# A change to a kernel

A Trainium2 kernel in raw Bass. Each change is traced through the code before it is run; then its result is given, and at the end why.

## The inputs

The reference program's inputs, by name, type and shape:

~~~text
x: float32 [2048, 256]
adj: float32 [2048, 2048]
L0_gnn_wq0: float32 [256, 256]
L0_gnn_bq0: float32 [256]
L0_gnn_wk0: float32 [256, 256]
L0_gnn_bk0: float32 [256]
L0_gnn_wv0: float32 [256, 256]
L0_gnn_bv0: float32 [256]
L0_gnn_wres: float32 [256, 256]
L0_gnn_bres: float32 [256]
L0_gnn_wq1: float32 [256, 256]
L0_gnn_bq1: float32 [256]
L0_gnn_wk1: float32 [256, 256]
L0_gnn_bk1: float32 [256]
L0_gnn_wv1: float32 [256, 256]
L0_gnn_bv1: float32 [256]
~~~

## The kernel

This version passes the check below.

~~~python
from contextlib import ExitStack
import concourse.bass as bass
from concourse import mybir
from concourse.alu_op_type import AluOpType as ALU
F32 = mybir.dt.float32
F32R = mybir.dt.float32r
ACT = mybir.ActivationFunctionType
AX = mybir.AxisListType
P = 128
N = 2048
D = 256
CC = D // P
TILES = N // P
PAIRS = TILES // 2
PAIR = 2 * P
BANK = 512
ROUNDS = N // BANK
BLOCKS = BANK // P
LAYERS = 2
DMA = 16
EPS = 1e-5
Q_SCALE = D ** -0.5
NEXT_WEIGHTS = {3: 0, 4: 1, 5: 2}
NEXT_EARLY = {TILES: (0, 1), TILES + 1: (2,), TILES + 2: (3, 4, 5, 6, 7)}
PARTS = ((0, 0), (1, 0), (0, 1))
WK, WQ, WV, WRES = range(4)
def two_layer_attention(nc, x, xT, adj, weights, cols, rows, ident_in, out):
    with ExitStack() as ctx:
        def sb(name, shape, dt=F32):
            return ctx.enter_context(nc.sbuf_tensor(name, shape, dt))
        def sem(name):
            return ctx.enter_context(nc.semaphore(name))
        x_t = sb("x_t", [P, CC, N])
        q_all = sb("q_all", [P, CC, N])
        k_hl = sb("k_hl", [P, 2, CC, N], F32R)
        v_hl = sb("v_hl", [P, 2, TILES * D], F32R)
        x1 = sb("x1", [P, TILES * D])
        w_hl = sb("w_hl", [P, 2, 4, CC, D], F32R)
        mixT = sb("mixT", [P, 2, 2, TILES, P], F32R)
        x_hl = sb("x_hl", [P, 2, 2, CC, PAIR], F32R)
        probs = sb("probs", [P, N])
        mix = sb("mix", [P, 2, N])
        ident = sb("ident", [P, P])
        q_hl = sb("q_hl", [P, 2, 2, CC, P], F32R)
        x_row = sb("x_row", [P, 2, D])
        y = sb("y", [P, 2, D])
        y_norm = sb("y_norm", [P, 2, D])
        b_col = sb("b_col", [P, LAYERS, 2, CC])
        bq_scaled = sb("bq_scaled", [P, LAYERS, CC])
        b_row = sb("b_row", [P, 3, D])
        chunk_max = sb("chunk_max", [P, 2, ROUNDS])
        neg_max = sb("neg_max", [P, 2])
        row_sum = sb("row_sum", [P, 2])
        inv_sum = sb("inv_sum", [P, 2])
        stats = sb("stats", [P, 2, 6])
        mean_var = sb("mean_var", [P, 2, 2])
        var_eps = sb("var_eps", [P, 2])
        inv_std = sb("inv_std", [P, 2])
        minus_half = sb("minus_half", [P, 1])
        eps = sb("eps", [P, 1])
        v_sum = [y, y_norm]
        w_raw = [[mix[:, 1, w * CC * D:(w + 1) * CC * D].rearrange("p (c n) -> p c n", c=CC) for w in range(4)],
                 [x_row[:], y_norm[:], x_row[:]]]
        psum = ctx.enter_context(nc.psum_tensor("psum", [P, 8, BANK], F32))
        scores_ps = psum[:, 0:ROUNDS, :]
        turned_ps = psum[:, ROUNDS:ROUNDS + 2, :]
        mixed_ps = psum[:, 6, 0:D]
        x1T_ps = psum[:, 7, 0:D]
        def early_ps(which, par):
            return psum[:, 2 * par + which, :]
        def late_ps(which, par):
            return psum[:, 4 + 2 * par + which, :]
        w_loaded = [sem(f"w_loaded{i}") for i in range(4)]
        b_loaded = sem("b_loaded")
        w_hi_done, w_lo_done = sem("w_hi_done"), sem("w_lo_done")
        bq_done = sem("bq_done")
        x_loaded = [sem(f"x_loaded{i}") for i in range(2)]
        x_hi_done, x_lo_done = sem("x_hi_done"), sem("x_lo_done")
        q_made, k_made, v_made, r_made = (sem(f"{n}_made") for n in "qkvr")
        q_kept, k_hi_kept = sem("q_kept"), sem("k_hi_kept")
        k_lo_kept, v_summed, r_kept = sem("k_lo_kept"), sem("v_summed"), sem("r_kept")
        v_hi_kept, v_lo_kept = sem("v_hi_kept"), sem("v_lo_kept")
        q_hi_ready, q_lo_ready = sem("q_hi_ready"), sem("q_lo_ready")
        scored = sem("scored")
        chunk_maxed, maxed = sem("chunk_maxed"), sem("maxed")
        exped = sem("exped")
        inverted = sem("inverted")
        adj_loaded = [sem(f"adj_loaded{i}") for i in range(2)]
        combined = sem("combined")
        turned = sem("turned")
        mix_hi, mix_lo = sem("mix_hi"), sem("mix_lo")
        mixed = sem("mixed")
        y_ready = sem("y_ready")
        x1_kept = sem("x1_kept")
        x1_turned = sem("x1_turned")
        x1T_kept = sem("x1T_kept")
        row_loaded = [sem(f"row_loaded{i}") for i in range(2)]
        x_added = sem("x_added")
        stats_made, moments_made = sem("stats_made"), sem("moments_made")
        eps_added, std_made = sem("eps_added"), sem("std_made")
        consts_made = sem("consts_made")
        normed = sem("normed")
        stored = [sem(f"stored{i}") for i in range(2)]
        block = ctx.enter_context(nc.Block())
        def on(t):
            return {"tile": t < TILES, "previous": 1 <= t <= TILES,
                    "second": 2 <= t <= TILES + 1, "third": 3 <= t <= TILES + 2,
                    "next": 1 <= t < TILES - 1}
        def over_steps(eng, step):
            for t in range(6):
                step(t, t % 2, on(t))
            with eng.Fori(3, TILES // 2 - 1) as i:
                for par in range(2):
                    step(i * 2 + par, par, on(6))
            for t in range(TILES - 2, TILES + 3):
                step(t, t % 2, on(t))
        @block.sync
        def _(sp):
            xT_v = xT.rearrange("(c p) n -> p c n", p=P)
            def load_weight(layer, w):
                sp.dma_start(w_raw[layer][w], weights[layer][w].rearrange("(c p) n -> p c n", p=P))\
                    .then_inc(w_loaded[w], DMA)
            def load_adj(layer, t):
                if layer or t:
                    sp.wait_ge(turned, (layer * TILES + t - 1) * ROUNDS) if layer else sp.wait_ge(w_lo_done, 4)
                sp.dma_start(mix[:, t], adj[t * P:(t + 1) * P, :]).then_inc(adj_loaded[t], DMA)
            load_weight(0, WK)
            sp.dma_start(x_t[:, :, 0:PAIR], xT_v[:, :, 0:PAIR]).then_inc(x_loaded[0], DMA)
            load_weight(0, WQ)
            sp.dma_start(x_t[:, :, PAIR:2 * PAIR], xT_v[:, :, PAIR:2 * PAIR]).then_inc(x_loaded[1], DMA)
            load_weight(0, WV)
            load_weight(0, WRES)
            with sp.Fori(1, PAIRS // 2) as i:
                for par in range(2):
                    cols_ = bass.ds((i * 2 + par) * PAIR, PAIR)
                    sp.wait_ge(x_loaded[par], i * DMA)
                    sp.dma_start(x_t[:, :, cols_], xT_v[:, :, cols_]).then_inc(x_loaded[par], DMA)
            for layer in range(LAYERS):
                load_adj(layer, 0)
                load_adj(layer, 1)
                with sp.Fori(1, TILES // 2) as i:
                    for par in range(2):
                        t = i * 2 + par
                        sp.wait_ge(turned, (t + (layer * TILES - 1)) * ROUNDS)
                        sp.dma_start(mix[:, par], adj[bass.ds(t * P, P), :])\
                            .then_inc(adj_loaded[par], DMA)
        @block.gpsimd
        def _(pool):
            pool.memset(minus_half[:], -0.5).then_inc(consts_made, 1)
            pool.memset(eps[:], EPS).then_inc(consts_made, 1)
            def keep_v_lo(layer):
                with pool.Fori(0, PAIRS // 2) as i:
                    for par in range(2):
                        p = i * 2 + par
                        pool.wait_ge(v_hi_kept, p + (layer * PAIRS + 1))
                        at = bass.ds(p * (2 * D), 2 * D)
                        pool.tensor_tensor(v_hl[:, 1, at], v_sum[par].rearrange("p h c -> p (h c)"),
                                           v_hl[:, 0, at].bitcast(F32), ALU.subtract).then_inc(v_lo_kept, 1)
            def keep_x1(t, par):
                pool.wait_ge(y_ready, t + 1)
                pool.tensor_copy(x1[:, bass.ds(t * D, D)], y[:, par]).then_inc(x1_kept, 1)
            def norm_step(t, par):
                pool.wait_ge(y_ready, t + (TILES + 1))
                if isinstance(t, int):
                    pool.wait_ge(row_loaded[par], DMA * (t // 2 + 1))
                else:
                    pool.wait_ge(row_loaded[par], (t + (2 - par)) * (DMA // 2))
                pool.tensor_tensor(y[:, par], y[:, par], x_row[:, par], ALU.add).then_inc(x_added, 1)
                pool.wait_ge(moments_made, t + 1)
                pool.tensor_tensor(var_eps[:, par:par + 1], mean_var[:, par, 1:2], eps[:], ALU.add)\
                    .then_inc(eps_added, 1)
                pool.wait_ge(eps_added, t + 1)
                pool.tensor_tensor(inv_std[:, par:par + 1], var_eps[:, par:par + 1], minus_half[:],
                                   ALU.pow).then_inc(std_made, 1)
            keep_v_lo(0)
            with pool.Fori(0, TILES // 2) as i:
                for par in range(2):
                    keep_x1(i * 2 + par, par)
            keep_v_lo(1)
            pool.wait_ge(consts_made, 2)
            with pool.Fori(0, TILES // 2) as i:
                for par in range(2):
                    norm_step(i * 2 + par, par)
        @block.scalar
        def _(act):
            act.dma_start(b_col[:], cols).then_inc(b_loaded, DMA)
            act.dma_start(ident[:], ident_in).then_inc(b_loaded, DMA)
            for i, b in enumerate(rows):
                act.dma_start(b_row[:, i], b.partition_broadcast(P)).then_inc(b_loaded, DMA)
            def load_next_weight(w):
                if w == WQ:
                    act.wait_ge(v_lo_kept, PAIRS)
                if w == WV:
                    act.wait_ge(w_lo_done, 4 + WK + 1)
                act.dma_start(w_raw[1][w], weights[1][w].rearrange("(c p) n -> p c n", p=P))\
                    .then_inc(w_loaded[w], DMA)
            def split_weight(layer, w):
                act.wait_ge(w_loaded[w], DMA * (layer + 1))
                nc.scalar.activation(w_hl[:, 0, w], w_raw[layer][w], ACT.Copy).then_inc(w_hi_done, 1)
            def split_x(layer, p, late):
                if p >= 2:
                    act.wait_ge(v_made if late else q_made, layer * PAIRS + p - 1)
                elif late:
                    act.wait_ge(q_made, layer * PAIRS + PAIRS - 1 + p)
                elif layer:
                    act.wait_ge(v_made, layer * PAIRS)
                if layer == 0:
                    act.wait_ge(x_loaded[p % 2], (p // 2 + 1) * DMA)
                else:
                    act.wait_ge(x1T_kept, 2 * p + 2)
                nc.scalar.activation(x_hl[:, p % 2, 0], x_t[:, :, p * PAIR:(p + 1) * PAIR], ACT.Copy)\
                    .then_inc(x_hi_done, 1)
            def keep_early(layer, p):
                m = layer * PAIRS + p
                at = slice(p * PAIR, (p + 1) * PAIR)
                act.wait_ge(k_made, m + 1)
                for cc in range(CC):
                    ins = nc.scalar.activation(k_hl[:, 0, cc, at], early_ps(WK, p % 2)[:, cc * PAIR:(cc + 1) * PAIR],
                                               ACT.Identity, bias=b_col[:, layer, 1, cc:cc + 1])
                ins.then_inc(k_hi_kept, 1)
                act.wait_ge(q_made, m + 1)
                for cc in range(CC):
                    ins = nc.scalar.activation(q_all[:, cc, at], early_ps(WQ, p % 2)[:, cc * PAIR:(cc + 1) * PAIR],
                                               ACT.Identity, bias=bq_scaled[:, layer, cc:cc + 1], scale=Q_SCALE)
                ins.then_inc(q_kept, 1)
            def keep_late(layer, p):
                act.wait_ge(v_summed, layer * PAIRS + p + 1)
                nc.scalar.activation(v_hl[:, 0, p * 2 * D:(p + 1) * 2 * D],
                                     v_sum[p % 2].rearrange("p h c -> p (h c)"), ACT.Copy)\
                    .then_inc(v_hi_kept, 1)
            def split_q(layer, t, par):
                n = t + layer * TILES
                if not isinstance(t, int) or n >= 2:
                    act.wait_ge(scored, (n - 1) * ROUNDS)
                nc.scalar.activation(q_hl[:, par, 0], q_all[:, :, bass.ds(t * P, P)], ACT.Copy)\
                    .then_inc(q_hi_ready, 1)
            def mix_hi_round(layer, t, par, j):
                n = t + layer * TILES
                act.wait_ge(turned, n * ROUNDS + (j + 1))
                if not isinstance(t, int) or n >= 2:
                    if j == 0:
                        act.wait_ge(mixed, n - 1)
                nc.scalar.activation(mixT[:, par, 0, BLOCKS * j:BLOCKS * (j + 1), :],
                                     turned_ps[:, j % 2, :].rearrange("p (k a) -> p k a", a=P),
                                     ACT.Copy).then_inc(mix_hi, 1)
            def late_half(layer, half):
                for p in range(half * PAIRS // 2, (half + 1) * PAIRS // 2):
                    keep_late(layer, p)
                    if p + 2 < PAIRS:
                        split_x(layer, p + 2, True)
            def step(layer, t, par, on):
                n = t + layer * TILES
                if layer == 1 and on["third"]:
                    if not isinstance(t, int) or t - 3 >= 2:
                        act.wait_ge(x_added, t - 4)
                    act.dma_start(x_row[:, 1 - par], x[bass.ds((t - 3) * P, P), :])\
                        .then_inc(row_loaded[1 - par], DMA)
                if layer == 1 and (not isinstance(t, int) or t >= 4):
                    store(t - 4, par)
                first = isinstance(t, int) and t < 2
                if layer == 0 and isinstance(t, int) and t == 2:
                    load_next_weight(WK)
                    load_next_weight(WQ)
                if layer == 0 and isinstance(t, int) and t == 4:
                    load_next_weight(WV)
                if on["previous"] and not first:
                    mix_hi_round(layer, t - 1, 1 - par, 0)
                if on["tile"]:
                    act.wait_ge(maxed, n + 1)
                    if not isinstance(t, int) or n >= 1:
                        act.wait_ge(combined, n * ROUNDS)
                    nc.scalar.activation(probs[:], scores_ps.rearrange("p j n -> p (j n)"), ACT.Exp,
                                         bias=neg_max[:, par:par + 1], scale=1.0,
                                         accum_out=row_sum[:, par:par + 1]).then_inc(exped, 1)
                if first:
                    late_half(layer, t)
                    if on["previous"]:
                        mix_hi_round(layer, t - 1, 1 - par, 0)
                if on["next"]:
                    split_q(layer, t + 1, 1 - par)
                if on["previous"]:
                    mix_hi_round(layer, t - 1, 1 - par, 1)
                if layer == 0 and on["third"]:
                    act.wait_ge(x1_turned, t - 2)
                    nc.scalar.activation(x_t[:, :, bass.ds((t - 3) * P, P)],
                                         x1T_ps.rearrange("p (c a) -> p c a", c=CC), ACT.Copy)\
                        .then_inc(x1T_kept, 1)
                if on["previous"]:
                    mix_hi_round(layer, t - 1, 1 - par, 2)
                    mix_hi_round(layer, t - 1, 1 - par, 3)
                if layer == 0 and isinstance(t, int) and t in NEXT_WEIGHTS:
                    split_weight(1, NEXT_WEIGHTS[t])
                if layer == 0 and isinstance(t, int) and t in NEXT_EARLY:
                    early(1, NEXT_EARLY[t])
            def store(t, par):
                act.wait_ge(normed, t + 1)
                act.dma_start(out[bass.ds(t * P, P), :], y_norm[:, par]).then_inc(stored[par], DMA)
            def early(layer, pairs):
                for p in pairs:
                    if p == 0:
                        split_x(layer, 0, False)
                        if layer == 0:
                            split_weight(0, WQ)
                        split_x(layer, 1, False)
                        if layer == 0:
                            split_weight(0, WV)
                            split_weight(0, WRES)
                            act.wait_ge(b_loaded, 5 * DMA)
                            act.wait_ge(bq_done, 1)
                    keep_early(layer, p)
                    if p + 2 < PAIRS:
                        split_x(layer, p + 2, False)
            split_weight(0, WK)
            early(0, range(PAIRS))
            for layer in range(LAYERS):
                for t in range(2):
                    split_q(layer, t, t)
                for p in range(2):
                    split_x(layer, p, True)
                over_steps(act, lambda t, par, on, layer=layer: step(layer, t, par, on))
            for t in range(TILES - 1, TILES):
                store(t, t % 2)
            for par in range(2):
                act.wait_ge(stored[par], DMA * (TILES // 2))
        @block.vector
        def _(dve):
            def split_weight(layer, w):
                dve.wait_ge(w_hi_done, 4 * layer + w + 1)
                nc.vector.tensor_tensor(w_hl[:, 1, w], w_raw[layer][w], w_hl[:, 0, w].bitcast(F32),
                                        ALU.subtract).then_inc(w_lo_done, 1)
            def split_x(layer, p, late):
                m = (2 * layer + late) * PAIRS + p
                dve.wait_ge(x_hi_done, m + 1)
                nc.vector.tensor_tensor(x_hl[:, p % 2, 1], x_t[:, :, p * PAIR:(p + 1) * PAIR],
                                        x_hl[:, p % 2, 0].bitcast(F32), ALU.subtract).then_inc(x_lo_done, 1)
            def keep_early(layer, p):
                at = slice(p * PAIR, (p + 1) * PAIR)
                dve.wait_ge(k_hi_kept, layer * PAIRS + p + 1)
                for cc in range(CC):
                    ins = nc.vector.scalar_tensor_tensor(
                        k_hl[:, 1, cc, at], early_ps(WK, p % 2)[:, cc * PAIR:(cc + 1) * PAIR],
                        b_col[:, layer, 1, cc:cc + 1], k_hl[:, 0, cc, at].bitcast(F32),
                        ALU.add, ALU.subtract)
                ins.then_inc(k_lo_kept, 1)
            def keep_late(layer, p):
                m = layer * PAIRS + p
                dve.wait_ge(v_made, m + 1)
                if m >= 2:
                    dve.wait_ge(v_lo_kept, m - 1)
                if layer == 1 and p == 0:
                    dve.wait_ge(x1_kept, TILES)
                for h in range(2):
                    ins = nc.vector.tensor_tensor(v_sum[p % 2][:, h], late_ps(1, p % 2)[:, h * D:(h + 1) * D],
                                                  b_row[:, 2 * layer], ALU.add)
                ins.then_inc(v_summed, 1)
                if layer == 0:
                    for h in range(2):
                        ins = nc.vector.tensor_tensor(x1[:, (2 * p + h) * D:(2 * p + h + 1) * D],
                                                      late_ps(0, p % 2)[:, h * D:(h + 1) * D],
                                                      b_row[:, 1], ALU.add)
                    ins.then_inc(r_kept, 1)
            def early(layer, pairs):
                for p in pairs:
                    if p == 0:
                        split_x(layer, 0, False)
                        if layer == 0:
                            split_weight(0, WQ)
                        split_x(layer, 1, False)
                        if layer == 0:
                            split_weight(0, WV)
                            split_weight(0, WRES)
                            dve.wait_ge(b_loaded, 5 * DMA)
                            nc.vector.tensor_scalar(bq_scaled[:], b_col[:, :, 0, :], Q_SCALE, None, ALU.mult)\
                                .then_inc(bq_done, 1)
                    keep_early(layer, p)
                    if p + 2 < PAIRS:
                        split_x(layer, p + 2, False)
            def late_half(layer, half):
                for p in range(half * PAIRS // 2, (half + 1) * PAIRS // 2):
                    keep_late(layer, p)
                    if p + 2 < PAIRS:
                        split_x(layer, p + 2, True)
            def split_q(layer, t, par):
                n = t + layer * TILES
                dve.wait_ge(q_hi_ready, n + 1)
                nc.vector.tensor_tensor(q_hl[:, par, 1], q_all[:, :, bass.ds(t * P, P)],
                                        q_hl[:, par, 0].bitcast(F32), ALU.subtract).then_inc(q_lo_ready, 1)
            def max_chunk(n, par, j):
                dve.wait_ge(scored, n * ROUNDS + (j + 1))
                nc.vector.reduce_max(chunk_max[:, par, j:j + 1], scores_ps[:, j, :], AX.X)\
                    .then_inc(chunk_maxed, 1)
            def invert(n, par):
                dve.wait_ge(exped, n + 1)
                nc.vector.reciprocal(inv_sum[:, par:par + 1], row_sum[:, par:par + 1]).then_inc(inverted, 1)
            def combine(n, par, j):
                if j == 0:
                    dve.wait_ge(inverted, n + 1)
                    if isinstance(n, int):
                        dve.wait_ge(adj_loaded[par], DMA * (n // 2 + 1))
                    else:
                        dve.wait_ge(adj_loaded[par], (n + (2 - par)) * (DMA // 2))
                at = slice(j * BANK, (j + 1) * BANK)
                nc.vector.scalar_tensor_tensor(mix[:, par, at], probs[:, at], inv_sum[:, par:par + 1],
                                               mix[:, par, at], ALU.mult, ALU.add).then_inc(combined, 1)
            def mix_lo_round(n, par, j):
                dve.wait_ge(mix_hi, n * ROUNDS + (j + 1))
                nc.vector.tensor_tensor(mixT[:, par, 1, BLOCKS * j:BLOCKS * (j + 1), :],
                                        turned_ps[:, j % 2, :].rearrange("p (k a) -> p k a", a=P),
                                        mixT[:, par, 0, BLOCKS * j:BLOCKS * (j + 1), :].bitcast(F32),
                                        ALU.subtract).then_inc(mix_lo, 1)
            def add_residual(layer, t, par):
                n = t + layer * TILES
                dve.wait_ge(mixed, n + 1)
                if layer == 0 and (not isinstance(t, int) or t >= 2):
                    dve.wait_ge(x1_kept, t - 1)
                    dve.wait_ge(x1_turned, t - 1)
                if layer == 1 and (not isinstance(t, int) or t >= 2):
                    dve.wait_ge(normed, t - 1)
                nc.vector.scalar_tensor_tensor(y[:, par], mixed_ps, 0.0, x1[:, bass.ds(t * D, D)],
                                               ALU.max, ALU.add).then_inc(y_ready, 1)
            def statistics(t, par):
                dve.wait_ge(x_added, t + 1)
                nc.vector.bn_stats(stats[:, par], y[:, par]).then_inc(stats_made, 1)
            def moments(t, par):
                nc.vector.bn_aggr(mean_var[:, par], stats[:, par]).then_inc(moments_made, 1)
            def normalize(t, par):
                dve.wait_ge(std_made, t + 1)
                if isinstance(t, int):
                    if t >= 2:
                        dve.wait_ge(stored[par], DMA * (t // 2))
                else:
                    dve.wait_ge(stored[par], (t - par) * (DMA // 2))
                nc.vector.tensor_scalar(y_norm[:, par], y[:, par], mean_var[:, par, 0:1],
                                        inv_std[:, par:par + 1], ALU.subtract, ALU.mult).then_inc(normed, 1)
            def step(layer, t, par, on):
                n = t + layer * TILES
                for j in range(ROUNDS):
                    if on["previous"] and j < 2:
                        combine(n - 1, 1 - par, 2 + j)
                    if on["third"] and j == 2:
                        add_residual(layer, t - 3, 1 - par)
                    if on["tile"]:
                        max_chunk(n, par, j)
                if on["tile"]:
                    dve.wait_ge(chunk_maxed, (n + 1) * ROUNDS)
                    nc.vector.tensor_reduce(neg_max[:, par:par + 1], chunk_max[:, par], AX.X, ALU.max,
                                            negate=True).then_inc(maxed, 1)
                if isinstance(t, int) and t < 2:
                    late_half(layer, t)
                if on["previous"]:
                    mix_lo_round(n - 1, 1 - par, 0)
                if layer == 1 and on["third"]:
                    statistics(t - 3, 1 - par)
                    dve.wait_ge(stats_made, t - 2)
                if on["previous"]:
                    mix_lo_round(n - 1, 1 - par, 1)
                if layer == 1 and on["third"]:
                    moments(t - 3, 1 - par)
                if on["next"]:
                    split_q(layer, t + 1, 1 - par)
                if on["tile"]:
                    invert(n, par)
                    combine(n, par, 0)
                if on["previous"]:
                    mix_lo_round(n - 1, 1 - par, 2)
                if on["tile"]:
                    combine(n, par, 1)
                if on["previous"]:
                    mix_lo_round(n - 1, 1 - par, 3)
                if layer == 1 and on["third"]:
                    normalize(t - 3, 1 - par)
                if layer == 0 and isinstance(t, int) and t in NEXT_WEIGHTS:
                    split_weight(1, NEXT_WEIGHTS[t])
                if layer == 0 and isinstance(t, int) and t in NEXT_EARLY:
                    early(1, NEXT_EARLY[t])
            split_weight(0, WK)
            early(0, range(PAIRS))
            for layer in range(LAYERS):
                for t in range(2):
                    split_q(layer, t, t)
                for p in range(2):
                    split_x(layer, p, True)
                over_steps(dve, lambda t, par, on, layer=layer: step(layer, t, par, on))
        @block.tensor
        def _(pe):
            def feature_major(bank, w, par):
                for cc in range(CC):
                    for i, (a, b) in enumerate(PARTS):
                        for dc in range(CC):
                            ins = nc.tensor.matmul(bank[:, cc * PAIR:(cc + 1) * PAIR],
                                                   w_hl[:, a, w, dc, cc * P:(cc + 1) * P],
                                                   x_hl[:, par, b, dc, :],
                                                   start=(i == 0 and dc == 0), stop=(i == 2 and dc == CC - 1))
                return ins
            def row_major(bank, w, par):
                for h in range(2):
                    for i, (a, b) in enumerate(PARTS):
                        for dc in range(CC):
                            ins = nc.tensor.matmul(bank[:, h * D:(h + 1) * D],
                                                   x_hl[:, par, a, dc, h * P:(h + 1) * P],
                                                   w_hl[:, b, w, dc, :],
                                                   start=(i == 0 and dc == 0), stop=(i == 2 and dc == CC - 1))
                return ins
            def make_early(layer, p, par):
                m = p + layer * PAIRS
                looped = not isinstance(p, int)
                pe.wait_ge(x_lo_done, p + (2 * layer * PAIRS + 1))
                if looped or p >= 2:
                    pe.wait_ge(k_lo_kept, m - 1)
                feature_major(early_ps(WK, par), WK, par).then_inc(k_made, 1)
                if looped or p >= 2:
                    pe.wait_ge(q_kept, m - 1)
                if layer == 0 and not looped and p == 0:
                    pe.wait_ge(w_lo_done, 2)
                feature_major(early_ps(WQ, par), WQ, par).then_inc(q_made, 1)
            def make_late(layer, p, par):
                m = p + layer * PAIRS
                pe.wait_ge(x_lo_done, p + ((2 * layer + 1) * PAIRS + 1))
                if p >= 2:
                    pe.wait_ge(v_summed, m - 1)
                    if layer == 0:
                        pe.wait_ge(r_kept, m - 1)
                if layer == 0:
                    row_major(late_ps(0, par), WRES, par)
                row_major(late_ps(1, par), WV, par).then_inc(v_made, 1)
            def late_half(layer, half):
                for p in range(half * PAIRS // 2, (half + 1) * PAIRS // 2):
                    make_late(layer, p, p % 2)
            def scores(layer, t, par):
                n = t + layer * TILES
                pe.wait_ge(q_lo_ready, n + 1)
                if isinstance(t, int) and t == 0:
                    pe.wait_ge(q_kept, PAIRS * (layer + 1))
                    pe.wait_ge(k_lo_kept, PAIRS * (layer + 1))
                else:
                    pe.wait_ge(exped, n)
                for j in range(ROUNDS):
                    for i, (a, b) in enumerate(PARTS):
                        for cc in range(CC):
                            ins = nc.tensor.matmul(scores_ps[:, j, :], q_hl[:, par, a, cc, :],
                                                   k_hl[:, b, cc, j * BANK:(j + 1) * BANK],
                                                   start=(i == 0 and cc == 0), stop=(i == 2 and cc == CC - 1))
                    ins.then_inc(scored, 1)
            def turn_round(n, par, j):
                pe.wait_ge(combined, n * ROUNDS + (j + 1))
                if isinstance(n, int) and n % TILES == 0 and j < 2:
                    pe.wait_ge(v_summed, (n // TILES + 1) * PAIRS)
                    pe.wait_ge(r_kept, PAIRS)
                if not isinstance(n, int) or n * ROUNDS + j >= 2:
                    pe.wait_ge(mix_lo, n * ROUNDS + (j - 1))
                for k in range(BLOCKS):
                    at = (BLOCKS * j + k) * P
                    ins = nc.tensor.transpose(turned_ps[:, j % 2, k * P:(k + 1) * P],
                                              mix[:, par, at:at + P], ident[:])
                ins.then_inc(turned, 1)
            def mix_round(n, par, j):
                pe.wait_ge(mix_lo, n * ROUNDS + (j + 1))
                if j == 0 and isinstance(n, int) and n % TILES == 0:
                    pe.wait_ge(v_lo_kept, (n // TILES + 1) * PAIRS)
                if j == 0 and (not isinstance(n, int) or n >= 1):
                    pe.wait_ge(y_ready, n)
                for bt in range(BLOCKS * j, BLOCKS * (j + 1)):
                    for i, (a, b) in enumerate(PARTS):
                        ins = nc.tensor.matmul(mixed_ps, mixT[:, par, a, bt, :],
                                               v_hl[:, b, bt * D:(bt + 1) * D],
                                               start=(bt == 0 and i == 0), stop=(bt == TILES - 1 and i == 2))
                if j == ROUNDS - 1:
                    ins.then_inc(mixed, 1)
            def turn_x1(t, par):
                pe.wait_ge(y_ready, t + 1)
                if not isinstance(t, int) or t >= 1:
                    pe.wait_ge(x1T_kept, t)
                for cc in range(CC):
                    ins = nc.tensor.transpose(x1T_ps[:, cc * P:(cc + 1) * P],
                                              y[:, par, cc * P:(cc + 1) * P], ident[:])
                ins.then_inc(x1_turned, 1)
            def step(layer, t, par, on):
                n = t + layer * TILES
                if on["tile"]:
                    scores(layer, t, par)
                if isinstance(t, int) and t < 2:
                    if layer == 1 and t == 0:
                        pe.wait_ge(w_lo_done, 7)
                        pe.wait_ge(x1T_kept, TILES)
                    late_half(layer, t)
                if layer == 0 and on["third"]:
                    turn_x1(t - 3, 1 - par)
                for j in range(ROUNDS):
                    if on["previous"]:
                        turn_round(n - 1, 1 - par, j)
                    if on["second"]:
                        mix_round(n - 2, par, j)
                if layer == 0 and isinstance(t, int) and t in NEXT_EARLY:
                    if t == TILES:
                        pe.wait_ge(exped, TILES)
                        pe.wait_ge(w_lo_done, 6)
                    for p in NEXT_EARLY[t]:
                        make_early(1, p, p % 2)
            pe.wait_ge(w_lo_done, 1)
            make_early(0, 0, 0)
            make_early(0, 1, 1)
            with pe.Fori(1, PAIRS // 2) as i:
                for par in range(2):
                    make_early(0, i * 2 + par, par)
            pe.wait_ge(b_loaded, 5 * DMA)
            pe.wait_ge(w_lo_done, 4)
            for layer in range(LAYERS):
                over_steps(pe, lambda t, par, on, layer=layer: step(layer, t, par, on))
def kernel(**inputs):
    import numpy as np
    import concourse.bacc as bacc
    from concourse.bass_utils import run_bass_kernel_spmd
    nc = bacc.Bacc("TRN2", target_bir_lowering=False, num_devices=1)
    arrays = {}
    def dram(name, a):
        a = np.ascontiguousarray(a)
        arrays[name] = a
        return nc.dram_tensor(name, a.shape, mybir.dt.from_np(a.dtype), kind="ExternalInput").ap()
    w = {k[len("L0_gnn_"):]: np.asarray(v) for k, v in inputs.items() if k.startswith("L0_gnn_")}
    x = np.asarray(inputs["x"])
    x_ap = dram("x_rows", x)
    xT_ap = dram("x_columns", x.T)
    adj_ap = dram("adj", np.asarray(inputs["adj"]))
    weights = [[dram(f"{name}T", w[name].T) for name in names]
               for names in (("wk0", "wq0", "wv0", "wres"), ("wk1", "wq1", "wv1"))]
    cols = dram("bias_columns", np.stack([[w[f"b{n}{layer}"].reshape(D // P, P) for n in "qk"]
                                          for layer in range(LAYERS)]).transpose(3, 0, 1, 2))
    rows = [dram(name, w[name]) for name in ("bv0", "bres", "bv1")]
    ident = dram("identity", np.eye(P, dtype=np.float32))
    out = nc.dram_tensor("out", (N, D), F32, kind="ExternalOutput").ap()
    two_layer_attention(nc, x_ap, xT_ap, adj_ap, weights, cols, rows, ident, out)
    return run_bass_kernel_spmd(nc, [arrays], core_ids=[0]).results[0]["out"]
~~~

## The check

Each version is built for the chip and then run in the instruction-level simulator with its race detector on. The run must end, and the outputs must be finite and agree with the reference within bounds. A version can fail by a data race, a semaphore race, a deadlock, NaN or inf, wrong values, a read of memory that it has not written, or a refusal by the build. The simulator fills memory that was never written with NaN and refuses most reads of bytes that still belong to an earlier tile.

## Change 1, to the kernel above

~~~diff
--- before.py
+++ after.py
@@ -22,6 +22,7 @@
 Q_SCALE = D ** -0.5
 NEXT_WEIGHTS = {3: 0, 4: 1, 5: 2}
 NEXT_EARLY = {TILES: (0, 1), TILES + 1: (2,), TILES + 2: (3, 4, 5, 6, 7)}
+LATE = ((0, 1), (2, 3, 4), (5, 6, 7))
 PARTS = ((0, 0), (1, 0), (0, 1))
 WK, WQ, WV, WRES = range(4)
 def two_layer_attention(nc, x, xT, adj, weights, cols, rows, ident_in, out):
@@ -59,6 +60,7 @@
         minus_half = sb("minus_half", [P, 1])
         eps = sb("eps", [P, 1])
         v_sum = [y, y_norm]
+        late_x = mixT.rearrange("p s h t a -> p (s h t a)").rearrange("p (h c n) -> p h c n", h=2, c=CC)
         w_raw = [[mix[:, 1, w * CC * D:(w + 1) * CC * D].rearrange("p (c n) -> p c n", c=CC) for w in range(4)],
                  [x_row[:], y_norm[:], x_row[:]]]
         psum = ctx.enter_context(nc.psum_tensor("psum", [P, 8, BANK], F32))
@@ -76,6 +78,7 @@
         bq_done = sem("bq_done")
         x_loaded = [sem(f"x_loaded{i}") for i in range(2)]
         x_hi_done, x_lo_done = sem("x_hi_done"), sem("x_lo_done")
+        late_hi_done, late_lo_done = sem("late_hi_done"), sem("late_lo_done")
         q_made, k_made, v_made, r_made = (sem(f"{n}_made") for n in "qkvr")
         q_kept, k_hi_kept = sem("q_kept"), sem("k_hi_kept")
         k_lo_kept, v_summed, r_kept = sem("k_lo_kept"), sem("v_summed"), sem("r_kept")
@@ -197,19 +200,23 @@
             def split_weight(layer, w):
                 act.wait_ge(w_loaded[w], DMA * (layer + 1))
                 nc.scalar.activation(w_hl[:, 0, w], w_raw[layer][w], ACT.Copy).then_inc(w_hi_done, 1)
-            def split_x(layer, p, late):
+            def split_x(layer, p):
                 if p >= 2:
-                    act.wait_ge(v_made if late else q_made, layer * PAIRS + p - 1)
-                elif late:
-                    act.wait_ge(q_made, layer * PAIRS + PAIRS - 1 + p)
-                elif layer:
-                    act.wait_ge(v_made, layer * PAIRS)
+                    act.wait_ge(q_made, layer * PAIRS + p - 1)
                 if layer == 0:
                     act.wait_ge(x_loaded[p % 2], (p // 2 + 1) * DMA)
                 else:
                     act.wait_ge(x1T_kept, 2 * p + 2)
                 nc.scalar.activation(x_hl[:, p % 2, 0], x_t[:, :, p * PAIR:(p + 1) * PAIR], ACT.Copy)\
                     .then_inc(x_hi_done, 1)
+            def split_late_x(layer, p):
+                at = slice(p * PAIR, (p + 1) * PAIR)
+                if layer == 0:
+                    act.wait_ge(x_loaded[p % 2], (p // 2 + 1) * DMA)
+                else:
+                    act.wait_ge(x1T_kept, 2 * p + 2)
+                    act.wait_ge(mixed, TILES)
+                nc.scalar.activation(late_x[:, 0, :, at], x_t[:, :, at], ACT.Copy).then_inc(late_hi_done, 1)
             def keep_early(layer, p):
                 m = layer * PAIRS + p
                 at = slice(p * PAIR, (p + 1) * PAIR)
@@ -243,11 +250,6 @@
                 nc.scalar.activation(mixT[:, par, 0, BLOCKS * j:BLOCKS * (j + 1), :],
                                      turned_ps[:, j % 2, :].rearrange("p (k a) -> p k a", a=P),
                                      ACT.Copy).then_inc(mix_hi, 1)
-            def late_half(layer, half):
-                for p in range(half * PAIRS // 2, (half + 1) * PAIRS // 2):
-                    keep_late(layer, p)
-                    if p + 2 < PAIRS:
-                        split_x(layer, p + 2, True)
             def step(layer, t, par, on):
                 n = t + layer * TILES
                 if layer == 1 and on["third"]:
@@ -273,7 +275,8 @@
                                          bias=neg_max[:, par:par + 1], scale=1.0,
                                          accum_out=row_sum[:, par:par + 1]).then_inc(exped, 1)
                 if first:
-                    late_half(layer, t)
+                    for p in LATE[t + 1]:
+                        keep_late(layer, p)
                     if on["previous"]:
                         mix_hi_round(layer, t - 1, 1 - par, 0)
                 if on["next"]:
@@ -298,10 +301,10 @@
             def early(layer, pairs):
                 for p in pairs:
                     if p == 0:
-                        split_x(layer, 0, False)
+                        split_x(layer, 0)
                         if layer == 0:
                             split_weight(0, WQ)
-                        split_x(layer, 1, False)
+                        split_x(layer, 1)
                         if layer == 0:
                             split_weight(0, WV)
                             split_weight(0, WRES)
@@ -309,14 +312,17 @@
                             act.wait_ge(bq_done, 1)
                     keep_early(layer, p)
                     if p + 2 < PAIRS:
-                        split_x(layer, p + 2, False)
+                        split_x(layer, p + 2)
+                    if 3 <= p < 7:
+                        split_late_x(layer, 2 * (p - 3))
+                        split_late_x(layer, 2 * (p - 3) + 1)
             split_weight(0, WK)
             early(0, range(PAIRS))
             for layer in range(LAYERS):
                 for t in range(2):
                     split_q(layer, t, t)
-                for p in range(2):
-                    split_x(layer, p, True)
+                for p in LATE[0]:
+                    keep_late(layer, p)
                 over_steps(act, lambda t, par, on, layer=layer: step(layer, t, par, on))
             for t in range(TILES - 1, TILES):
                 store(t, t % 2)
@@ -328,11 +334,15 @@
                 dve.wait_ge(w_hi_done, 4 * layer + w + 1)
                 nc.vector.tensor_tensor(w_hl[:, 1, w], w_raw[layer][w], w_hl[:, 0, w].bitcast(F32),
                                         ALU.subtract).then_inc(w_lo_done, 1)
-            def split_x(layer, p, late):
-                m = (2 * layer + late) * PAIRS + p
-                dve.wait_ge(x_hi_done, m + 1)
+            def split_x(layer, p):
+                dve.wait_ge(x_hi_done, layer * PAIRS + p + 1)
                 nc.vector.tensor_tensor(x_hl[:, p % 2, 1], x_t[:, :, p * PAIR:(p + 1) * PAIR],
                                         x_hl[:, p % 2, 0].bitcast(F32), ALU.subtract).then_inc(x_lo_done, 1)
+            def split_late_x(layer, p):
+                at = slice(p * PAIR, (p + 1) * PAIR)
+                dve.wait_ge(late_hi_done, layer * PAIRS + p + 1)
+                nc.vector.tensor_tensor(late_x[:, 1, :, at], x_t[:, :, at], late_x[:, 0, :, at].bitcast(F32),
+                                        ALU.subtract).then_inc(late_lo_done, 1)
             def keep_early(layer, p):
                 at = slice(p * PAIR, (p + 1) * PAIR)
                 dve.wait_ge(k_hi_kept, layer * PAIRS + p + 1)
@@ -362,10 +372,10 @@
             def early(layer, pairs):
                 for p in pairs:
                     if p == 0:
-                        split_x(layer, 0, False)
+                        split_x(layer, 0)
                         if layer == 0:
                             split_weight(0, WQ)
-                        split_x(layer, 1, False)
+                        split_x(layer, 1)
                         if layer == 0:
                             split_weight(0, WV)
                             split_weight(0, WRES)
@@ -374,12 +384,10 @@
                                 .then_inc(bq_done, 1)
                     keep_early(layer, p)
                     if p + 2 < PAIRS:
-                        split_x(layer, p + 2, False)
-            def late_half(layer, half):
-                for p in range(half * PAIRS // 2, (half + 1) * PAIRS // 2):
-                    keep_late(layer, p)
-                    if p + 2 < PAIRS:
-                        split_x(layer, p + 2, True)
+                        split_x(layer, p + 2)
+                    if 3 <= p < 7:
+                        split_late_x(layer, 2 * (p - 3))
+                        split_late_x(layer, 2 * (p - 3) + 1)
             def split_q(layer, t, par):
                 n = t + layer * TILES
                 dve.wait_ge(q_hi_ready, n + 1)
@@ -434,10 +442,13 @@
                                         inv_std[:, par:par + 1], ALU.subtract, ALU.mult).then_inc(normed, 1)
             def step(layer, t, par, on):
                 n = t + layer * TILES
+                tail = isinstance(t, int) and t >= TILES
                 for j in range(ROUNDS):
+                    if on["third"] and tail and j == 0:
+                        add_residual(layer, t - 3, 1 - par)
                     if on["previous"] and j < 2:
                         combine(n - 1, 1 - par, 2 + j)
-                    if on["third"] and j == 2:
+                    if on["third"] and not tail and j == 2:
                         add_residual(layer, t - 3, 1 - par)
                     if on["tile"]:
                         max_chunk(n, par, j)
@@ -446,7 +457,8 @@
                     nc.vector.tensor_reduce(neg_max[:, par:par + 1], chunk_max[:, par], AX.X, ALU.max,
                                             negate=True).then_inc(maxed, 1)
                 if isinstance(t, int) and t < 2:
-                    late_half(layer, t)
+                    for p in LATE[t + 1]:
+                        keep_late(layer, p)
                 if on["previous"]:
                     mix_lo_round(n - 1, 1 - par, 0)
                 if layer == 1 and on["third"]:
@@ -478,8 +490,8 @@
             for layer in range(LAYERS):
                 for t in range(2):
                     split_q(layer, t, t)
-                for p in range(2):
-                    split_x(layer, p, True)
+                for p in LATE[0]:
+                    keep_late(layer, p)
                 over_steps(dve, lambda t, par, on, layer=layer: step(layer, t, par, on))
         @block.tensor
         def _(pe):
@@ -492,19 +504,19 @@
                                                    x_hl[:, par, b, dc, :],
                                                    start=(i == 0 and dc == 0), stop=(i == 2 and dc == CC - 1))
                 return ins
-            def row_major(bank, w, par):
+            def row_major(bank, w, p):
                 for h in range(2):
                     for i, (a, b) in enumerate(PARTS):
                         for dc in range(CC):
                             ins = nc.tensor.matmul(bank[:, h * D:(h + 1) * D],
-                                                   x_hl[:, par, a, dc, h * P:(h + 1) * P],
+                                                   late_x[:, a, dc, (2 * p + h) * P:(2 * p + h + 1) * P],
                                                    w_hl[:, b, w, dc, :],
                                                    start=(i == 0 and dc == 0), stop=(i == 2 and dc == CC - 1))
                 return ins
             def make_early(layer, p, par):
                 m = p + layer * PAIRS
                 looped = not isinstance(p, int)
-                pe.wait_ge(x_lo_done, p + (2 * layer * PAIRS + 1))
+                pe.wait_ge(x_lo_done, m + 1)
                 if looped or p >= 2:
                     pe.wait_ge(k_lo_kept, m - 1)
                 feature_major(early_ps(WK, par), WK, par).then_inc(k_made, 1)
@@ -513,20 +525,17 @@
                 if layer == 0 and not looped and p == 0:
                     pe.wait_ge(w_lo_done, 2)
                 feature_major(early_ps(WQ, par), WQ, par).then_inc(q_made, 1)
-            def make_late(layer, p, par):
+            def make_late(layer, p):
                 m = p + layer * PAIRS
-                pe.wait_ge(x_lo_done, p + ((2 * layer + 1) * PAIRS + 1))
+                pe.wait_ge(late_lo_done, m + 1)
                 if p >= 2:
                     pe.wait_ge(v_summed, m - 1)
                     if layer == 0:
                         pe.wait_ge(r_kept, m - 1)
                 if layer == 0:
-                    row_major(late_ps(0, par), WRES, par)
-                row_major(late_ps(1, par), WV, par).then_inc(v_made, 1)
-            def late_half(layer, half):
-                for p in range(half * PAIRS // 2, (half + 1) * PAIRS // 2):
-                    make_late(layer, p, p % 2)
-            def scores(layer, t, par):
+                    row_major(late_ps(0, p % 2), WRES, p)
+                row_major(late_ps(1, p % 2), WV, p).then_inc(v_made, 1)
+            def scores(layer, t, par, after_bank=None):
                 n = t + layer * TILES
                 pe.wait_ge(q_lo_ready, n + 1)
                 if isinstance(t, int) and t == 0:
@@ -541,6 +550,8 @@
                                                    k_hl[:, b, cc, j * BANK:(j + 1) * BANK],
                                                    start=(i == 0 and cc == 0), stop=(i == 2 and cc == CC - 1))
                     ins.then_inc(scored, 1)
+                    if after_bank:
+                        after_bank(j)
             def turn_round(n, par, j):
                 pe.wait_ge(combined, n * ROUNDS + (j + 1))
                 if isinstance(n, int) and n % TILES == 0 and j < 2:
@@ -576,26 +587,38 @@
                 ins.then_inc(x1_turned, 1)
             def step(layer, t, par, on):
                 n = t + layer * TILES
-                if on["tile"]:
+                if isinstance(t, int) and t == 0:
+                    if layer == 1:
+                        pe.wait_ge(w_lo_done, 7)
+                    for p in LATE[0]:
+                        make_late(layer, p)
+                if isinstance(t, int) and t == 2:
+                    scores(layer, t, par, lambda j: turn_round(n - 2, par, j))
+                elif on["tile"]:
                     scores(layer, t, par)
                 if isinstance(t, int) and t < 2:
-                    if layer == 1 and t == 0:
-                        pe.wait_ge(w_lo_done, 7)
-                        pe.wait_ge(x1T_kept, TILES)
-                    late_half(layer, t)
-                if layer == 0 and on["third"]:
+                    for p in LATE[t + 1]:
+                        make_late(layer, p)
+                    return
+                tail = isinstance(t, int) and t >= TILES
+                if layer == 0 and on["third"] and not tail:
                     turn_x1(t - 3, 1 - par)
                 for j in range(ROUNDS):
                     if on["previous"]:
                         turn_round(n - 1, 1 - par, j)
                     if on["second"]:
                         mix_round(n - 2, par, j)
+                if layer == 0 and tail and t == TILES + 2:
+                    make_early(1, 3, 1)
+                if layer == 0 and tail:
+                    turn_x1(t - 3, 1 - par)
                 if layer == 0 and isinstance(t, int) and t in NEXT_EARLY:
                     if t == TILES:
                         pe.wait_ge(exped, TILES)
                         pe.wait_ge(w_lo_done, 6)
                     for p in NEXT_EARLY[t]:
-                        make_early(1, p, p % 2)
+                        if p != 3:
+                            make_early(1, p, p % 2)
             pe.wait_ge(w_lo_done, 1)
             make_early(0, 0, 0)
             make_early(0, 1, 1)
~~~

### Trace

1. The diff, in order.
   - `LATE` holds three groups of pairs: (0,1), (2,3,4), (5,6,7).
   - `late_x` is a view of `mixT`.
   - `late_hi_done` and `late_lo_done` are new semaphores.
   - ACT: `split_x` loses its late form, and `split_late_x` writes `late_x[:, 0]`. `late_half` goes. Keeps follow `LATE`, with group 0 before the steps. `early` splits late x at p = 3..6.
   - DVE: the same, writing `late_x[:, 1]`. `add_residual` moves to j = 0 for t >= TILES.
   - PE: `row_major` reads `late_x`, `make_early` waits on `m + 1`, and `make_late` waits on `late_lo_done`.
   - PE: `scores` takes `after_bank`. `step` makes group 0 first, returns early for t < 2, turns tile 0 inside the scores of t = 2, and reorders the tail around `turn_x1` and `make_early(1, 3, 1)`.

2. Shapes of the view. `mixT` is [P, 2, 2, 16, 128], or 8192 elements per partition. `late_x` is [P, 2, 2, n] with n = 2048, also 8192. The same bytes are reused, so SBUF does not grow. `v_sum[par].rearrange` already uses the method on a tensor handle. The matmul slices are 128 stationary columns and 256 moving columns, which fit a bank.

3. Who writes `late_x` before its first read? ACT's `split_late_x` runs at early p = 3..6 for pairs 0,1 / 2,3 / 4,5 / 6,7 and increments `late_hi_done` to 8. DVE waits for `layer * PAIRS + p + 1`, writes the low half and increments `late_lo_done`. `make_late` waits for `late_lo_done >= m + 1`, so pair 0 needs 1 and pair 7 needs 8. The x columns are covered by `x_loaded[p % 2] >= (p // 2 + 1) * DMA`: 16 for pair 0, 64 for pair 7. Each of those loads waits for the preceding count on its semaphore, so the counts are not ambiguous.

4. Can `mixT` be overwritten while PE still reads `late_x` in layer 0? The first `mix_hi_round` on ACT is in step t = 1, after `keep_late` of pairs 5..7. The last of those waits for `v_summed >= 8`, which follows `v_made >= 8` on DVE. All the late matmuls have then finished.

5. PSUM and the early counts. Late products use banks 4/5 for even pairs and 6/7 for odd ones; scores use 0..3. Pair 2 reuses 4/5 after `v_summed >= 1` and `r_kept >= 1`. `make_early` in layer 0 waits for `x_lo_done >= p + 1`; in layer 1 it waits for 9 to 16. This matches eight splits per layer now that late splits count elsewhere.

6. PE, layer 0, first trips. Step 0: `make_late` 0 and 1, `scores(0)`, `make_late` 2, 3, 4, return. Pair 4 needs `v_summed >= 3`. DVE gives 2 before the steps and the third in step 0 after the maxima of tile 0, whose scores are already issued. Step 1: `scores(1)` needs `q_lo_ready >= 2` (from the two splits before the steps) and `exped >= 1`; then come `make_late` 5, 6, 7 and the return. No `turn_round` has been issued yet, so `turned` is 0.

7. PE step 2 calls `scores(layer, t, par, lambda j: turn_round(n - 2, par, j))`. Inside it the first line is `pe.wait_ge(q_lo_ready, n + 1)`, here 3, and then `exped >= 2`. The first round of transposes of tile 0, which raises `turned` to 1, comes only after the matmuls of score bank 0 of tile 2. Question: can the third `q_lo_ready` arrive while `turned` is 0?

8. The third increment is DVE's `split_q` of tile 2, called as `split_q(layer, t + 1, 1 - par)` under `on["next"]`. `next` is 1 <= t < 15, so step 0 makes none and step 1 makes tile 2's. It waits for `q_hi_ready >= 3`, which is ACT's `split_q` of tile 2 in ACT's step 1.

9. ACT, step 1. The exp of tile 1 waits for `maxed >= 2` and `combined >= 4`. DVE's step 1 supplies both, since `combine(0, 0, 2)` and `combine(0, 0, 3)` come in its first two rounds and tile 1's maximum follows. Under `if first:` ACT then runs `keep_late` 5..7 and `mix_hi_round(layer, t - 1, 1 - par, 0)`. That call begins `act.wait_ge(turned, n * ROUNDS + (j + 1))`, with n = 0 and j = 0, so 1. Only below it stands `if on["next"]: split_q(...)`. ACT's program order puts the wait for `turned >= 1` ahead of `q_hi_ready` 3.

10. The circle: ACT waits for `turned >= 1`. PE's only increment towards it is behind `q_lo_ready >= 3`. DVE's third `q_lo_ready` needs `q_hi_ready >= 3`, which ACT makes after its wait. DVE has a second block in step 1: `mix_lo_round(0, 0, 0)` waits for `mix_hi >= 1` before its own `split_q`, and `mix_hi` is ACT's blocked instruction. No other line increments `turned` or `q_lo_ready` here. In the old order PE's step 1 turned tile 0 itself, before any scores of tile 2. The new `return` removed exactly that.

11. Could PE's queue let transposes overtake the wait? The Trainium skill's TensorE page allows only weight loads to be pulled ahead and keeps matmuls in program order. The transpose is a matmul behind the score matmuls, so it cannot run first.

12. Remaining places, briefly. Layer 1's `split_late_x` waits for `mixed >= TILES`, so tile 15's reads of `mixT` are over before `late_x` overwrites it. The tail moves `add_residual` ahead of the last combines and `turn_x1` behind the mix rounds, and `make_early(1, 3, 1)` is hoisted. All of this lies after layer 0's step 2 and is never reached.

13. Weighing. Up to the stall, the new accesses are ordered by the waits in steps 3 to 5, and the operands look legal. The cycle of step 10 depends only on program order and counts, so it holds on every schedule. The forecast is that the run stops in layer 0, with PE at the scores of tile 2, ACT at the first mix round of tile 0 and DVE at the matching low part.

Verdict before the run: it deadlocks (chance of passing: 2 in 100).

### Result

The version deadlocked.

~~~text
DeadlockException: Deadlock detected!
simulate(): machine quiescent with 14 timeline(s) still parked — deadlock:
  Core 0: DVE waits for ACT, ACT waits for PE, PE waits for DVE.
  The program has branches, so an instruction said to be still to come may never run.
  Core 0: DVE is stuck at I-1181 (TensorTensor, kernel.py:415): mix_hi (Sem136) is 0 and must be >= 1. ACT I-440 (Activation, kernel.py:250) would add 1, but ACT is stuck at it; 79 more instructions would add to it.
  Core 0: ACT is stuck at I-440 (Activation, kernel.py:250)
~~~

## Trying a fix

Steps 8 to 10 of the trace found it: DVE I-1181 wants `mix_hi` >= 1, which ACT I-440, parked in `mix_hi_round`, must add. ACT waits for PE and PE for DVE's `q_lo_ready` 3. Both ACT and DVE must split tile 2's q before their first mix round.

~~~diff
--- before.py
+++ after.py
@@ -278,8 +278,8 @@
                     for p in LATE[t + 1]:
                         keep_late(layer, p)
-                    if on["previous"]:
-                        mix_hi_round(layer, t - 1, 1 - par, 0)
                 if on["next"]:
                     split_q(layer, t + 1, 1 - par)
+                if first and on["previous"]:
+                    mix_hi_round(layer, t - 1, 1 - par, 0)
                 if on["previous"]:
                     mix_hi_round(layer, t - 1, 1 - par, 1)
@@ -460,4 +460,6 @@
                     for p in LATE[t + 1]:
                         keep_late(layer, p)
+                if isinstance(t, int) and t == 1:
+                    split_q(layer, t + 1, 1 - par)
                 if on["previous"]:
                     mix_lo_round(n - 1, 1 - par, 0)
@@ -469,5 +471,5 @@
                 if layer == 1 and on["third"]:
                     moments(t - 3, 1 - par)
-                if on["next"]:
+                if on["next"] and not (isinstance(t, int) and t == 1):
                     split_q(layer, t + 1, 1 - par)
                 if on["tile"]:
~~~

In step 1 tile 2's q needs only `scored` >= 4, already reached, so `q_lo_ready` reaches 3 and PE can start tile 2 and turn tile 0 between its banks. DVE still makes one split per tile, so no count changes. The turns need `combined` up to 4 and `mix_lo` up to 2, both obtainable. The risk is the tail and layer 1, never run so far; their counts and the reuse of `mixT` appear ordered, so a pass is likely. Chance of passing: 88 in 100.

The patched version passed the check.

The pass confirms that the cycle is gone and that layer 1 and the tail finish in the simulator; the patched version was not run on a chip. It cures the fault: two splits move, no wait is added, and the turning of tile 0 inside tile 2's scores stays. "must split tile 2's q before their first mix round" is too strong: it holds only while PE keeps that order; turning tile 0 before tile 2's scores would also break the circle. No run tested either move alone.

## Why change 1 failed

The deciding rule comes from the code: a wait holds back all that follows it in its engine's program order, so a count cannot arrive if its increment stands behind a wait that depends on it. Before the change, PE's step 1 turned tile 0 ahead of any score of tile 2, so ACT and DVE could stop for the mix rounds first.

The Trainium skill's hang page names unsatisfiable waits as a cause of hangs, and its TensorE page keeps matmuls in program order, so a chip would hang too (not run).

The trace in hindsight. Steps 7 to 10 decided it, and they hold. Step 10 even names the DVE block at which the message puts I-1181. The failing run shows DVE and ACT stopped at the first mix round of layer 0; PE's own line is not printed, so its place rests on the trace. That run does not reach the layer 1 overlay and the tail order of step 12. The patched version keeps those lines and passed, which settles them for the simulator only.

To carry over. When a producer's work is moved behind another wait, as PE's turning of tile 0 was moved into tile 2's scores, follow that wait back through each engine's program order. Check that no engine stops for the moved result before it issues what the new wait needs.
